# A change to a kernel

A Trainium2 kernel in raw Bass. Each change is traced through the code before it is run; then its result is given, and at the end why.

## The inputs

From the reference program:

~~~python
kernel_name = 'mk_pixart_resid_d1_seqx_r4_7ef65d'
~~~

The reference program's inputs, by name, type and shape:

~~~text
x: float32 [16, 128, 256]
ctx_1024: float32 [16, 128, 256]
cond_1024: float32 [16, 256]
L0_xcond_ln1_w: float32 [256]
L0_xcond_ln1_b: float32 [256]
L0_xcond_ln2_w: float32 [256]
L0_xcond_ln2_b: float32 [256]
L0_xcond_Wq: float32 [1024, 256]
L0_xcond_Wkv: float32 [2048, 256]
L0_xcond_Wo: float32 [256, 1024]
L0_ffn_router_DE: float32 [256, 8]
L0_ffn_w1_eDF: float32 [8, 256, 704]
L0_ffn_w3_eDF: float32 [8, 256, 704]
L0_ffn_w2_eFD: float32 [8, 704, 256]
L0_ffn_ws1_DF: float32 [256, 704]
L0_ffn_ws3_DF: float32 [256, 704]
L0_ffn_ws2_FD: float32 [704, 256]
~~~

## The kernel

This version passes the check below. Parts that the changes do not touch are left out, as marked.

~~~python
from contextlib import ExitStack
import concourse.bass as bass
from concourse import mybir
FP32 = mybir.dt.float32
FP32R = mybir.dt.float32r
I32 = mybir.dt.int32
ALU = mybir.AluOpType
ACT = mybir.ActivationFunctionType
AX = mybir.AxisListType
NB = 16
P = 128
D = 256
KD = D // 128
NH = 16
DH = 64
INNER = NH * DH
NP = NH // 2
KC = INNER // 128
KEYS = 2 * P
HP = NP // 2
LOOPS = (NB - 4) // 2
EPS = 1e-5
QSCALE = 1.0 / DH ** 0.5
NE = 8
F = 704
FT = (F + 127) // 128
FM = (FT - 1) * 128
FL = F - FM
TOK = NB * P
NT = TOK // P + NE - 1
DI = D + 1
NOBODY = 2.0 * TOK
GT = 512
NG = TOK // GT
AHEAD = GT // P
assert AHEAD + 2 * FT == NB
UNIT = [("q", 0, 0), ("k", 0, 0), ("k", 1, 0), ("v", 0, 0), ("v", 0, 1),
        ("q", 1, 0), ("k", 2, 0), ("k", 3, 0), ("v", 1, 0), ("v", 1, 1)]
NU = len(UNIT)
OWN = [slice(0, DH), slice(DH, 2 * DH)]
LOS = sum(u[0] != "v" for u in UNIT)
KUNIT, QUNIT = ([k for k, u in enumerate(UNIT) if u[0] == kind] for kind in "kq")
def fwidth(f):
    return FL if f == FT - 1 else 128
def build(nc, a, out):
    ctx = ExitStack()
    with ctx:
        def dram(name, shape):
            return nc.dram_tensor(name, shape, FP32, kind="Internal").ap()
        def sb(name, shape, dt=FP32):
            return ctx.enter_context(nc.sbuf_tensor(name, shape, dt))
        mem = {
# ... lines 53 to 57 left out
            "PS": ctx.enter_context(nc.psum_tensor("PS", [128, 8, 512], FP32)),
# ... lines 59 to 63 left out
def attention_part(nc, a, mem):
    C, IDENT, PS, base = mem["C"], mem["IDENT"], mem["PS"], mem["base"]
    WS13, WS2 = mem["WS13"], mem["WS2"]
    ctx = ExitStack()
    with ctx:
        def sb(name, shape, dt=FP32):
            return ctx.enter_context(nc.sbuf_tensor(name, shape, dt))
        def sem(name):
            return ctx.enter_context(nc.semaphore(name))
        WQ = sb("WQ", [128, KD, INNER])
        STAGE = sb("STAGE", [128, 2, KD * INNER])
        WKVH = sb("WKVH", [128, KD, 2 * INNER], FP32R)
        WKVL = sb("WKVL", [128, KD, 2 * INNER], FP32R)
        WOH = sb("WOH", [128, KC, D], FP32R)
        WOL = sb("WOL", [128, KC, D], FP32R)
        LNP = sb("LNP", [128, 4, KD])
        COND = sb("COND", [128, KD, NB])
        LATA = sb("LATA", [128, KD, NB])
        LATC = sb("LATC", [128, KD, NB])
        AFF = sb("AFF", [128, 2, KD])
        CN = sb("CN", [128, D])
        XN = sb("XN", [128, D])
        ST = sb("ST", [128, 4, 6])
        MV = sb("MV", [128, 4, 2])
        VE = sb("VE", [128, 4])
        RS = sb("RS", [128, 4])
        MHALF = sb("MHALF", [128, 2])
        EPST = sb("EPST", [128, 2])
        RC = sb("RC", [128, D])
        RX = sb("RX", [128, D])
        RR = sb("RR", [128, D])
        X2 = sb("X2", [128, D])
        ZERO = sb("ZERO", [128, DI])
        KVF = [sb(f"KVF{i}", [128, KD, KEYS]) for i in range(2)]
        KVH = [sb(f"KVH{i}", [128, KD, KEYS], FP32R) for i in range(2)]
        KVL = [sb(f"KVL{i}", [128, KD, KEYS], FP32R) for i in range(2)]
        KT = sb("KT", [128, 2, NP, KEYS], FP32R)
        QT = sb("QT", [128, 2, NP, P], FP32R)
        QTL = sb("QTL", [128, NP, P], FP32R)
        V = sb("V", [128, 2, INNER])
        PR = [sb(f"PR{i}", [128, 2, KEYS]) for i in range(2)]
        PT = [sb(f"PT{i}", [128, 4, P]) for i in range(2)]
        NMX = sb("NMX", [128, 2, 2])
        SUM = sb("SUM", [128, 2, 2])
        RINV = sb("RINV", [128, 2, 2])
        OTH = sb("OTH", [128, KC, P], FP32R)
        OTL = sb("OTL", [128, KC, P], FP32R)
        PROJ = [0, 1]
        LG = 2
        PTB = [4, 5]
        OB = 6
        MISC = 7
        d_small = sem("d_small")
        d_rows = sem("d_rows")
        d_rr = sem("d_rr")
        d_wq = sem("d_wq")
        d_wk = sem("d_wk")
        d_wv = sem("d_wv")
        d_wo = sem("d_wo")
        d_w2 = sem("d_w2")
        d_w13 = [sem(f"d_w13_{k}") for k in range(KD)]
        d_rt = sem("d_rt")
        d_x1 = sem("d_x1")
        d_zero = sem("d_zero")
        p_const = sem("p_const")
        p_ident = sem("p_ident")
        p_wo = sem("p_wo")
        p_woh = sem("p_woh")
        p_wsh = sem("p_wsh")
        p_wsl = sem("p_wsl")
        a_kv_hi = sem("a_kv_hi")
        v_kv_lo = sem("v_kv_lo")
        v_cond = sem("v_cond")
        v_aff = sem("v_aff")
        v_st = sem("v_st")
        v_mv = sem("v_mv")
        p_ve = sem("p_ve")
        p_rs = sem("p_rs")
        v_xn1 = sem("v_xn1")
        v_xn = sem("v_xn")
        v_st2 = sem("v_st2")
        v_mv2 = sem("v_mv2")
        p_ve2 = sem("p_ve2")
        p_rs2 = sem("p_rs2")
        t_in = sem("t_in")
        v_kvf = sem("v_kvf")
        a_kvh = sem("a_kvh")
        p_kvl = sem("p_kvl")
        t_unit = sem("t_unit")
        a_unit = sem("a_unit")
        v_unit = sem("v_unit")
        t_lg = sem("t_lg")
        v_mx = sem("v_mx")
        a_exp = sem("a_exp")
        v_rinv = sem("v_rinv")
        v_pr = sem("v_pr")
        t_pt = sem("t_pt")
        a_pt = sem("a_pt")
# ... lines 162 to 173 left out
        def _(sp):
            def one(t, n):
                return t[n] if isinstance(n, int) else t[bass.ds(n, 1), :, :].rearrange("a p d -> (a p) d")
            def load_rows(n):
                if not isinstance(n, int) or n:
                    sp.wait_ge(v_xn1, n)
                sp.dma_start(RC[:, :], one(a["ctx"], n)).then_inc(d_rows, 16)
                sp.dma_start(RX[:, :], one(a["x"], n)).then_inc(d_rows, 16)
            def load_residual(n):
                if not isinstance(n, int) or n:
                    sp.wait_ge(v_res, n)
                sp.dma_start(RR[:, :], one(a["x"], n)).then_inc(d_rr, 16)
# ... lines 186 to 201 left out
            sp.dma_start(mem["RT"][:, :, :], a["router"].rearrange("(k p) e -> p k e", p=128)).then_inc(d_rt, 16)
            sp.wait_ge(p_const, 4)
            for t in range(NT):
                sp.dma_start(mem["xs"][t * P:(t + 1) * P, :], ZERO[:, :]).then_inc(d_zero, 16)
            def load_w13(k):
                sp.dma_start(STAGE[:, k, 0:2 * F], a["ws13"][:, k, :]).then_inc(d_w13[k], 16)
            def store_sum(n):
                sp.wait_ge(v_res, n + 1)
                dst = base[P * n:P * (n + 1), :] if isinstance(n, int) else base[bass.ds(n * P, P), :]
                sp.dma_start(dst, X2[:, :]).then_inc(d_x1, 16)
            with sp.Fori(1, NB - 2) as n:
                load_rows(n + 2)
# ... lines 214 to 227 left out
        def _(pool):
            pool.memset(MHALF[:, :], -0.5).then_inc(p_const, 1)
            pool.memset(ZERO[:, 0:D], 0.0).then_inc(p_const, 1)
            pool.memset(ZERO[:, D:DI], NOBODY).then_inc(p_const, 1)
            pool.memset(EPST[:, :], EPS).then_inc(p_const, 1)
            pool.memset(IDENT[:, :], 0.0).then_inc(p_ident, 1)
            pool.wait_ge(p_ident, 1)
            pool.affine_select(out=IDENT[:, :], in_=IDENT[:, :], compare_op=ALU.not_equal, fill=1.0,
                               base=0, pattern=[[-1, 128]], channel_multiplier=1).then_inc(p_ident, 1)
            pool.wait_ge(p_const, 4)
            def rstd(lo, n, var_ready, ve_sem, done, count):
                pool.wait_ge(var_ready, count)
                pool.tensor_tensor(VE[:, lo:lo + n], MV[:, lo:lo + n, 1], EPST[:, 0:n], ALU.add).then_inc(ve_sem, 1)
                pool.wait_ge(ve_sem, count)
                pool.tensor_tensor(RS[:, lo:lo + n], VE[:, lo:lo + n], MHALF[:, 0:n], ALU.pow).then_inc(done, 1)
            def kv_lo(n, par):
                pool.wait_ge(a_kvh, n + 1)
                pool.tensor_tensor(KVL[par][:, :, :], KVF[par][:, :, :], KVH[par][:, :, :].bitcast(FP32),
                                   ALU.subtract).then_inc(p_kvl, 1)
            def norms(n):
                rstd(0, 2, v_mv, p_ve, p_rs, n + 1)
                rstd(2, 1, v_mv2, p_ve2, p_rs2, n + 1)
            def batch(b, par, first=False, following=True, norm=True):
                if following:
                    kv_lo(b + 1, 1 - par)
                if norm:
                    norms(b + 2)
                if not first:
                    rstd(3, 1, v_mv3, p_ve3, p_rs3, b)
            def split(hi, lo, src, hi_done, lo_done, n):
                pool.tensor_copy(hi, src).then_inc(hi_done, 1)
                pool.wait_ge(hi_done, n)
                return pool.tensor_tensor(lo, src, hi.bitcast(FP32), ALU.subtract)
            norms(0)
            kv_lo(0, 0)
# ... lines 263 to 274 left out
            split(WS2[0][0:FL, FT - 1, :], WS2[1][0:FL, FT - 1, :], w2[0:FL, FT - 1, :], p_wsh, p_wsl, 2)\
                .then_inc(p_wsl, 1)
            batch(NB - 2, 0, norm=False)
            pool.wait_ge(d_w13[0], 16)
            split(WS13[0][:, 0, :], WS13[1][:, 0, :], STAGE[:, 0, 0:2 * F], p_wsh, p_wsl, 3).then_inc(p_wsl, 1)
            batch(NB - 1, 1, following=False, norm=False)
            pool.wait_ge(d_w13[1], 16)
            split(WS13[0][:, 1, :], WS13[1][:, 1, :], STAGE[:, 1, 0:2 * F], p_wsh, p_wsl, 4).then_inc(p_wsl, 1)
            rstd(3, 1, v_mv3, p_ve3, p_rs3, NB)
        def row(t, b):
            return t[:, b, 0:D] if isinstance(b, int) else t[:, bass.ds(b, 1), 0:D].rearrange("p a d -> p (a d)")
        def col(t, b):
            return t[:, :, b] if isinstance(b, int) else t[:, :, bass.ds(b, 1)].rearrange("p k a -> p (k a)")
        @block.scalar
        def _(act):
            def kv_hi(n, par):
                act.wait_ge(v_kvf, n + 1)
                act.activation(KVH[par][:, :, :], KVF[par][:, :, :], ACT.Copy).then_inc(a_kvh, 1)
            def unit(n, k):
                kind, i, tile = UNIT[k]
                act.wait_ge(t_unit, NU * n + k + 1)
                src = PS[:, PROJ[k % 2], :]
                later = not isinstance(n, int) or n > 0
                if kind == "q":
                    if later:
                        act.wait_ge(t_lg, NP * (n - 1) + HP * (i + 1))
                    part = slice(HP * i, HP * (i + 1))
                    for own in range(2):
                        for to in range(2):
                            last = act.activation(QT[OWN[to], own, part, :],
                                                  src[OWN[own], :].rearrange("p (j q) -> p j q", j=HP),
                                                  ACT.Copy, scale=QSCALE)
                    last.then_inc(a_unit, 1)
                elif kind == "k":
                    if later:
                        act.wait_ge(t_lg, NP * (n - 1) + 2 * (i + 1))
                    for own in range(2):
                        last = act.activation(KT[OWN[own], own, 2 * i:2 * i + 2, :],
                                              src[OWN[own], :].rearrange("p (j q) -> p j q", j=2), ACT.Copy)
                    last.then_inc(a_unit, 1)
                else:
                    if later:
                        act.wait_ge(t_pv, NP * (n - 1) + HP * (i + 1))
                    act.activation(V[:, tile, 512 * i:512 * (i + 1)], src, ACT.Copy).then_inc(a_unit, 1)
            def exps(b, j):
                for h in range(2):
                    if h == 0:
                        act.wait_ge(v_mx, NP * b + j + 1)
                        if not (isinstance(b, int) and NP * b + j < 2):
                            act.wait_ge(t_pt, NP * b + j - 1)
                    act.activation(PR[j % 2][:, h, :], PS[:, LG + h, 0:KEYS], ACT.Exp, bias=NMX[:, j % 2, h:h + 1],
                                   accum_out=SUM[:, j % 2, h:h + 1]).then_inc(a_exp, 1)
            def copy_pt(b, j):
                act.wait_ge(t_pt, NP * b + j + 1)
                if not (isinstance(b, int) and NP * b + j < 2):
                    act.wait_ge(t_pv, NP * b + j - 1)
                act.activation(PT[j % 2][:, :, :], PS[:, PTB[j % 2], :].rearrange("p (c q) -> p c q", c=4),
                               ACT.Copy).then_inc(a_pt, 1)
            def o_hi(b, half):
                act.wait_ge(t_pv, NP * b + HP * (half + 1))
                if half == 0 and not (isinstance(b, int) and b == 0):
                    act.wait_ge(t_wo, b)
                act.activation(OTH[:, HP * half:HP * half + HP, :], PS[:, OB, :].rearrange("p (j q) -> p j q", j=HP),
                               ACT.Copy).then_inc(a_oh, 1)
            def batch(b, par, first=False, last=False):
                for j in range(NP):
                    exps(b, j)
                    for n, k in filler(b, j, last, False):
                        unit(n, k)
                    if j == 1 and not first:
                        o_hi(b - 1, 1)
                    if j == HP + 1:
                        o_hi(b, 0)
                    if j == 2 and not last:
                        kv_hi(b + 1, 1 - par)
                    for n, k in filler(b, j, last, True):
                        unit(n, k)
                    if not first or j > 0:
                        copy_pt(*at(b, j - 1))
            for half, ready in ((0, d_wk), (1, d_wv)):
                act.wait_ge(ready, 16)
                act.activation(WKVH[:, :, INNER * half:INNER * (half + 1)],
# ... lines 357 to 372 left out
        def _(dve):
            def norm_stats(n):
                dve.wait_ge(d_rows, 32 * (n + 1))
                dve.bn_stats(ST[:, 0, :], RC[:, :])
                dve.bn_stats(ST[:, 1, :], RX[:, :]).then_inc(v_st, 1)
                dve.wait_ge(v_st, n + 1)
                dve.nop(nofuse=True)
                dve.bn_aggr(MV[:, 0, :], ST[:, 0, :])
                dve.bn_aggr(MV[:, 1, :], ST[:, 1, :]).then_inc(v_mv, 1)
            def norm_rows(n, guard=True):
                dve.wait_ge(p_rs, n + 1)
                if guard:
                    dve.wait_ge(t_in, n)
                dve.tensor_scalar(CN[:, :], RC[:, :], MV[:, 0, 0:1], RS[:, 0:1], ALU.subtract, ALU.mult)
                dve.tensor_scalar(XN[:, :], RX[:, :], MV[:, 1, 0:1], RS[:, 1:2], ALU.subtract, ALU.mult)\
                   .then_inc(v_xn1, 1)
                dve.wait_ge(v_xn1, n + 1)
                dve.bn_stats(ST[:, 2, :], XN[:, :]).then_inc(v_st2, 1)
                dve.wait_ge(v_st2, n + 1)
                dve.nop(nofuse=True)
                dve.bn_aggr(MV[:, 2, :], ST[:, 2, :]).then_inc(v_mv2, 1)
            def norm_again(n):
                dve.tensor_copy(AFF[:, 0, :], col(LATA, n))
                dve.tensor_copy(AFF[:, 1, :], col(LATC, n)).then_inc(v_aff, 1)
                dve.wait_ge(p_rs2, n + 1)
                dve.tensor_scalar(XN[:, :], XN[:, :], MV[:, 2, 0:1], RS[:, 2:3], ALU.subtract, ALU.mult)\
                   .then_inc(v_xn, 1)
            def modulate(n, par):
                dve.wait_ge(t_in, n + 1)
                dve.wait_ge(v_aff, n + 1)
                if not isinstance(n, int) or n > 1:
                    dve.wait_ge(p_kvl, n - 1)
                for k in range(KD):
                    src = PS[:, MISC, KEYS * k:KEYS * (k + 1)]
                    dve.tensor_scalar(KVF[par][:, k, 0:P], src[:, 0:P], LNP[:, 0, k:k + 1], LNP[:, 1, k:k + 1],
                                      ALU.mult, ALU.add)
                    last = dve.tensor_scalar(KVF[par][:, k, P:KEYS], src[:, P:KEYS], AFF[:, 0, k:k + 1],
                                             AFF[:, 1, k:k + 1], ALU.mult, ALU.add)
                last.then_inc(v_kvf, 1)
            def unit_lo(n, k):
                kind, i, _ = UNIT[k]
                src = PS[:, PROJ[k % 2], :]
                dve.wait_ge(a_unit, NU * n + k + 1)
                if kind == "q":
                    part = slice(HP * i, HP * (i + 1))
                    for own in range(2):
                        last = dve.scalar_tensor_tensor(
                            QTL[OWN[own], part, :], src[OWN[own], :].rearrange("p (j q) -> p j q", j=HP), QSCALE,
                            QT[OWN[own], own, part, :].bitcast(FP32), ALU.mult, ALU.subtract)
                    last.then_inc(v_unit, 1)
                elif kind == "k":
                    part = slice(2 * i, 2 * i + 2)
                    for own in range(2):
                        last = dve.tensor_tensor(KT[OWN[1 - own], own, part, :],
                                                 src[OWN[own], :].rearrange("p (j q) -> p j q", j=2),
                                                 KT[OWN[own], own, part, :].bitcast(FP32), ALU.subtract)
                    last.then_inc(v_unit, 1)
            def row_max(b, j):
                dve.wait_ge(t_lg, NP * b + j + 1)
                if not (isinstance(b, int) and NP * b + j < 2):
                    dve.wait_ge(a_exp, 2 * (NP * b + j - 1))
                dve.tensor_reduce(NMX[:, j % 2, :], PS[:, LG:LG + 2, 0:KEYS], AX.X, ALU.max, negate=True)\
                   .then_inc(v_mx, 1)
            def normalise(b, j):
                for h in range(2):
                    n = 2 * (NP * b + j) + h + 1
                    dve.wait_ge(a_exp, n)
                    dve.reciprocal(RINV[:, j % 2, h:h + 1], SUM[:, j % 2, h:h + 1]).then_inc(v_rinv, 1)
                    dve.wait_ge(v_rinv, n)
                    last = dve.tensor_scalar(PR[j % 2][:, h, :], PR[j % 2][:, h, :], RINV[:, j % 2, h:h + 1], None,
                                             ALU.mult)
                last.then_inc(v_pr, 1)
            def o_lo(b, half):
                dve.wait_ge(a_oh, 2 * b + half + 1)
                lo, hi = HP * half, HP * half + HP
                dve.tensor_tensor(OTL[:, lo:hi, :], PS[:, OB, :].rearrange("p (j q) -> p j q", j=HP),
                                  OTH[:, lo:hi, :].bitcast(FP32), ALU.subtract).then_inc(v_ol, 1)
            def residual(b):
                dve.wait_ge(t_wo, b + 1)
                dve.wait_ge(d_rr, 16 * (b + 1))
                if not isinstance(b, int) or b:
                    dve.wait_ge(d_x1, 16 * b)
                dve.tensor_tensor(X2[:, :], PS[:, MISC, 0:D], RR[:, :], ALU.add).then_inc(v_res, 1)
                dve.wait_ge(v_res, b + 1)
                dve.bn_stats(ST[:, 3, :], X2[:, :]).then_inc(v_st3, 1)
                dve.wait_ge(v_st3, b + 1)
                dve.nop(nofuse=True)
                dve.bn_aggr(MV[:, 3, :], ST[:, 3, :]).then_inc(v_mv3, 1)
            def expert_input(b):
                dve.wait_ge(p_rs3, b + 1)
                dve.tensor_scalar(row(C, b), X2[:, :], MV[:, 3, 0:1], RS[:, 3:4], ALU.subtract, ALU.mult)\
                   .then_inc(v_x2, 1)
            def batch(b, par, first=False, following=True, norm=True):
                for j in range(NP):
                    row_max(b, j)
                    for n, k in filler(b, j - 1, not following, True):
                        unit_lo(n, k)
                    if j == 2 and following:
                        modulate(b + 1, 1 - par)
                    if norm and j in (3, 4, 6):
                        {3: norm_stats, 4: norm_rows, 6: norm_again}[j](b + 2)
                    if j == 7 and not first:
                        residual(b - 1)
                    normalise(b, j)
                    for n, k in filler(b, j, not following, False):
                        unit_lo(n, k)
                    if j == 1 and not first:
                        o_lo(b - 1, 1)
                    if j == HP + 1:
                        o_lo(b, 0)
                    if j == 7 and not first:
                        expert_input(b - 1)
            norm_stats(0)
            dve.wait_ge(d_small, 16 * 2)
            dve.tensor_scalar(LATA[:, :, :], COND[:, :, :], 1.0, None, ALU.add).then_inc(v_cond, 1)
            dve.wait_ge(v_cond, 1)
            for k in range(KD):
                dve.tensor_scalar(LATC[:, k, :], LATA[:, k, :], LNP[:, 3, k:k + 1], None, ALU.mult).then_inc(v_cond, 1)
            dve.wait_ge(v_cond, 3)
            for k in range(KD):
                dve.tensor_scalar(LATA[:, k, :], LATA[:, k, :], LNP[:, 2, k:k + 1], None, ALU.mult)
            dve.tensor_tensor(LATC[:, :, :], LATC[:, :, :], COND[:, :, :], ALU.add).then_inc(v_cond, 1)
            dve.wait_ge(v_cond, 4)
            norm_rows(0, guard=False)
            norm_again(0)
            modulate(0, 0)
            for half in range(2):
                dve.wait_ge(a_kv_hi, half + 1)
                part = slice(INNER * half, INNER * (half + 1))
                dve.tensor_tensor(WKVL[:, :, part], STAGE[:, half, :].rearrange("p (k e) -> p k e", k=KD),
                                  WKVH[:, :, part].bitcast(FP32), ALU.subtract).then_inc(v_kv_lo, 1)
                if half == 0:
                    unit_lo(0, 0)
            for k in range(1, NU // 2):
                unit_lo(0, k)
            norm_stats(1)
            norm_rows(1)
            norm_again(1)
            batch(0, 0, first=True)
            with dve.Fori(0, LOOPS) as i:
                batch(2 * i + 1, 1)
                batch(2 * i + 2, 0)
            batch(NB - 3, 1)
            batch(NB - 2, 0, norm=False)
            batch(NB - 1, 1, following=False, norm=False)
            o_lo(NB - 1, 1)
            residual(NB - 1)
            expert_input(NB - 1)
        @block.tensor
        def _(pe):
            def transpose_inputs(n):
                pe.wait_ge(v_xn, n + 1)
                for k in range(KD):
                    for i, src in enumerate((CN, XN)):
                        last = pe.transpose(PS[:, MISC, KEYS * k + P * i:KEYS * k + P * (i + 1)],
                                            src[:, 128 * k:128 * (k + 1)], IDENT[:, :])
                last.then_inc(t_in, 1)
            def split3(dst, stat, mov, steps, begin=True, end=True):
                todo = [(k, s, m) for k in steps for s, m in ((0, 0), (0, 1), (1, 0))]
                for n, (k, s, m) in enumerate(todo):
                    last = pe.matmul(dst, stat(s, k), mov(m, k), start=begin and n == 0,
                                     stop=end and n == len(todo) - 1)
                return last
# ... lines 536 to 538 left out
            def unit(n, k, par):
                kind, i, tile = UNIT[k]
                kv = (KVH[par], KVL[par])
                dst = PS[:, PROJ[k % 2], :]
                if not isinstance(n, int) or NU * n + k > 1:
                    before, pk = (n, k - 2) if k > 1 else (n - 1, k + NU - 2)
                    if UNIT[pk][0] == "v":
                        pe.wait_ge(a_unit, NU * before + pk + 1)
                    else:
                        pe.wait_ge(v_unit, lo_count(before, pk))
                if kind == "q":
                    if i == 0:
                        pe.wait_ge(v_kvf, n + 1)
                    for j in range(HP):
                        e = 128 * (HP * i + j)
                        for c in range(KD):
                            last = pe.matmul(dst[:, P * j:P * (j + 1)], WQ[:, c, e:e + 128], KVF[par][:, c, P:KEYS],
                                             start=c == 0, stop=c == KD - 1)
                elif kind == "k":
                    if i == 0:
                        pe.wait_ge(a_kvh, n + 1)
                        pe.wait_ge(p_kvl, n + 1)
                    for j in range(2):
                        e = 128 * (2 * i + j)
                        last = split3(dst[:, KEYS * j:KEYS * (j + 1)], lambda s, c: wkv[s][:, c, e:e + 128],
                                      lambda m, c: kv[m][:, c, :], range(KD))
                else:
                    e = INNER + 512 * i
                    last = split3(dst, lambda s, c: kv[s][:, c, P * tile:P * (tile + 1)],
                                  lambda m, c: wkv[m][:, c, e:e + 512], range(KD))
                last.then_inc(t_unit, 1)
            def logits(b, j):
                pe.wait_ge(v_unit, lo_count(b, max(KUNIT[j // 2], QUNIT[j // HP])))
                if not (isinstance(b, int) and NP * b + j < 1):
                    pe.wait_ge(a_exp, 2 * (NP * b + j))
                for h in range(2):
                    pe.matmul(PS[:, LG + h, 0:KEYS], QT[:, h, j, :], KT[:, h, j, :], start=True, stop=False)
                for h in range(2):
                    last = pe.matmul(PS[:, LG + h, 0:KEYS], QTL[OWN[h], j, :], KT[OWN[h], h, j, :],
                                     start=False, stop=True)
                last.then_inc(t_lg, 1)
            def transpose_probs(b, j):
                pe.wait_ge(v_pr, NP * b + j + 1)
                if not (isinstance(b, int) and NP * b + j < 2):
                    pe.wait_ge(a_pt, NP * b + j - 1)
                for h in range(2):
                    for t in range(2):
                        c = 2 * h + t
                        last = pe.transpose(PS[:, PTB[j % 2], P * c:P * (c + 1)], PR[j % 2][:, h, P * t:P * (t + 1)],
                                            IDENT[:, :])
                last.then_inc(t_pt, 1)
            def times_v(b, j):
                pe.wait_ge(a_unit, NU * b + (NU if j >= HP else NU // 2))
                pe.wait_ge(a_pt, NP * b + j + 1)
                if j % HP == 0 and not (isinstance(b, int) and b == 0 and j == 0):
                    pe.wait_ge(v_ol, 2 * b + j // HP)
                for t in range(2):
                    for h in range(2):
                        e = 128 * j + DH * h
                        last = pe.matmul(PS[DH * h:DH * (h + 1), OB, P * (j % HP):P * (j % HP + 1)],
                                         V[:, t, e:e + DH], PT[j % 2][:, 2 * h + t, :],
                                         start=t == 0, stop=t == 1)
                last.then_inc(t_pv, 1)
            def output_projection(b, half):
                pe.wait_ge(v_ol, 2 * b + 2)
                pe.wait_ge(v_kvf, min(b + 3, NB) if isinstance(b, int) else b + 3)
                last = split3(PS[:, MISC, 0:D], lambda s, c: oT[s][:, c, :], lambda m, c: wo[m][:, c, :],
                              range(HP * half, HP * half + HP), begin=half == 0, end=half == 1)
                if half == 1:
                    last.then_inc(t_wo, 1)
            def batch(b, par, first=False, last=False):
                for j in range(NP):
                    logits(b, j)
                    if j == 2 and not last:
                        transpose_inputs(b + 1)
                    if j == HP + 1 and not first:
                        output_projection(b - 1, 1)
                    for n, k in filler(b, j, last, False):
                        unit(n, k, par if k >= NU // 2 else 1 - par)
                    if not first or j > 1:
                        times_v(*at(b, j - 2))
                    if j == 3 and not first:
                        output_projection(b - 1, 0)
                    for n, k in filler(b, j, last, True):
                        unit(n, k, par if k >= NU // 2 else 1 - par)
                    if not first or j > 0:
                        transpose_probs(*at(b, j - 1))
            pe.wait_ge(p_ident, 2)
            transpose_inputs(0)
            pe.wait_ge(d_wq, 16)
            for k in range(NU // 2):
                if k == 1:
                    pe.wait_ge(v_kv_lo, 1)
                if k == 3:
                    pe.wait_ge(v_kv_lo, 2)
                unit(0, k, 0)
            batch(0, 0, first=True)
            pe.wait_ge(p_wo, 1)
            with pe.Fori(0, LOOPS) as i:
                batch(2 * i + 1, 1)
                batch(2 * i + 2, 0)
            batch(NB - 3, 1)
            batch(NB - 2, 0)
            batch(NB - 1, 1, last=True)
            times_v(NB - 1, NP - 2)
            transpose_probs(NB - 1, NP - 1)
            times_v(NB - 1, NP - 1)
            for half in range(2):
                output_projection(NB - 1, half)
def filler(b, j, last, behind):
    if last:
        ks = [] if behind or j > 4 else [NU // 2 + j]
    else:
        ks = ({1: [7], 5: [11], 6: [13]} if behind else {0: [5], 1: [6], 2: [8], 3: [9], 4: [10], 6: [12], 7: [14]})\
            .get(j, [])
    return [(b, k) if k < NU else (b + 1, k - NU) for k in ks]
def at(b, j):
    return (b, j) if j >= 0 else (b - 1, NP + j)
def between(f):
    return range(AHEAD + 2 * f, AHEAD + 2 * f + 2) if f >= 0 else range(0)
def lo_count(n, k):
    return LOS * n + sum(UNIT[i][0] != "v" for i in range(k + 1))
def load_w2(sp, dst, tiles, last, done):
    sp.dma_start(dst[:, 0:FT - 1, :], tiles).then_inc(done, 16)
    sp.dma_start(dst[0:FL, FT - 1, :], last).then_inc(done, 16)
def experts_part(nc, a, mem, out):
    C, IDENT, PS, RT = mem["C"], mem["IDENT"], mem["PS"], mem["RT"]
    WS13, WS2, xs, base = mem["WS13"], mem["WS2"], mem["xs"], mem["base"]
    ctx = ExitStack()
    with ctx:
        def sb(name, shape, dt=FP32):
            return ctx.enter_context(nc.sbuf_tensor(name, shape, dt))
        def sem(name):
            return ctx.enter_context(nc.semaphore(name))
        X = sb("X", [128, NB, D])
        W13 = [sb(f"W13_{i}", [128, KD, 2 * F]) for i in range(2)]
        W2 = [sb(f"W2_{i}", [128, FT, D]) for i in range(2)]
        XTF = [sb(f"XTF{i}", [128, KD, P]) for i in range(2)]
        XT = [sb(f"XT{p}", [128, KD, TOK], FP32R) for p in "HL"]
        MIDF = [sb(f"MIDF{i}", [128, GT]) for i in range(2)]
        MID = [sb(f"MID{p}", [128, FT, GT], FP32R) for p in "HL"]
        SC = sb("SC", [128, NB, NE])
        BEST = sb("BEST", [128, NB])
        ONE = sb("ONE", [128, NB, NE])
        CAND = sb("CAND", [128, NB, NE])
        IDX = sb("IDX", [128, NB])
        IOTA_I = sb("IOTA_I", [128, NE + NE * NB + NT * NE + NB], I32)
        IOTA = sb("IOTA", [128, NE + NE * NB + NT * NE + NB])
        UPPER = sb("UPPER", [128, 128])
        ONES = sb("ONES", [128, 128])
        GATE = sb("GATE", [128, NB])
        RANK = sb("RANK", [128, NB, NE])
        CNT = [sb(f"CNT{i}", [128, NB + 1, NE]) for i in range(2)]
        NTE = sb("NTE", [128, NE])
        HIT = sb("HIT", [128, NE, NB])
        ENDT = sb("ENDT", [128, NE + 1])
        OWN = sb("OWN", [128, NT, NE])
        ETF = sb("ETF", [128, NT])
        ETI = sb("ETI", [1, NT], I32)
        POSF = sb("POSF", [128, NB])
        POSI = sb("POSI", [128, NB], I32)
        XS = [sb(f"XS{i}", [128, DI]) for i in range(2)]
        WHO = sb("WHO", [128, NT], I32)
        XST = [sb(f"XST{i}", [128, KD, P]) for i in range(2)]
        SIL = sb("SIL", [128, FT * P])
        MRT = [sb(f"MRT{i}", [128, FT * P]) for i in range(2)]
        YS = [sb(f"YS{i}", [128, D]) for i in range(2)]
        BASE = [sb(f"BASE{i}", [128, D]) for i in range(2)]
        TRB = [0, 1]
        RTB = 2
        HB = [(3, 4), (5, 6)]
        OUTB = [7, 0]
        EH = [0, 3]
        EX = 6
        EY = 7
# ... lines 714 to 752 left out
        def hidden_of(par):
            return PS[:, EH[par]:EH[par] + 3, :].rearrange("p b f -> p (b f)")
        def lhs13(w, k, i):
            lo = FM if i == 2 * (FT - 1) else 128 * i if i < FT - 1 else F + FL + 128 * (i - FT + 1)
            return w[:, k, lo:lo + 128]
        def tile_rows(t, n):
            return t[n * P:(n + 1) * P, :] if isinstance(n, int) else t[bass.ds(n * P, P), :]
        @block.sync
        def _(sp):
            def expert_of(t):
                return sp.value_load(ETI[0:1, t:t + 1] if isinstance(t, int) else ETI[0:1, bass.ds(t, 1)],
                                     min_val=0, max_val=NE - 1)
            def load_hidden(t, par, first=False):
                e = expert_of(t)
                if not first:
                    sp.wait_ge(t_eh, t - 1)
                sp.dma_start(W13[par][:, :, :], a["w13"][bass.ds(e, 1), :, :, :].rearrange("a p k f -> p (a k) f"))\
                  .then_inc(d_w13[par], 16)
            def load_output(t, par, first=False):
                e = expert_of(t)
                if not first:
                    sp.wait_ge(t_ey, t - 1)
                load_w2(sp, W2[par], a["w2"][bass.ds(e, 1), :, :, :].rearrange("a p k d -> p (a k) d"),
                        a["w2_last"][bass.ds(e, 1), :, :].rearrange("a p d -> (a p) d"), d_w2[par])
# ... lines 777 to 797 left out
        def _(pool):
# ... lines 799 to 809 left out
            def x_lo(t, par):
                pool.wait_ge(a_xth, t + 1)
                dst = XT[1][:, :, t * P:(t + 1) * P] if isinstance(t, int) else XT[1][:, :, bass.ds(t * P, P)]
                hi = XT[0][:, :, t * P:(t + 1) * P] if isinstance(t, int) else XT[0][:, :, bass.ds(t * P, P)]
                pool.tensor_tensor(dst, XTF[par][:, :, :], hi.bitcast(FP32), ALU.subtract).then_inc(p_xtl, 1)
            with pool.Fori(0, NB // 2) as i:
                x_lo(2 * i, 0)
# ... lines 817 to 829 left out
            def gather_base(t):
                pool.wait_ge(a_who, t + 1)
                if t >= 2:
                    pool.wait_ge(v_ey, t - 1)
                pool.indirect_dma_start(out=BASE[t % 2][:, :], out_offset=None, in_=base,
                                        in_offset=bass.IndirectOffsetOnAxis(ap=WHO[:, t:t + 1], axis=0),
                                        bounds_check=TOK - 1, oob_is_err=False).then_inc(d_base[t % 2], 16)
            gather_base(0)
            for t in range(NT):
# ... lines 839 to 841 left out
                pool.indirect_dma_start(out=out, out_offset=bass.IndirectOffsetOnAxis(ap=WHO[:, t:t + 1], axis=0),
                                        in_=YS[t % 2][:, :], in_offset=None,
                                        bounds_check=TOK - 1, oob_is_err=False).then_inc(d_y[t % 2], 16)
            for par in range(2):
                pool.wait_ge(d_y[par], 16 * ((NT + 1 - par) // 2))
        @block.scalar
        def _(act):
            def x_hi(t, par, free=True):
                act.wait_ge(t_xt, t + 1)
                if free:
                    act.wait_ge(p_xtl, t - 1)
                    act.wait_ge(t_sc, t - 1)
                act.activation(XTF[par][:, :, :], PS[:, TRB[par], 0:KD * P].rearrange("p (k q) -> p k q", k=KD),
                               ACT.Copy).then_inc(a_xtf, 1)
                act.wait_ge(a_xtf, t + 1)
                dst = XT[0][:, :, t * P:(t + 1) * P] if isinstance(t, int) else XT[0][:, :, bass.ds(t * P, P)]
                act.activation(dst, XTF[par][:, :, :], ACT.Copy).then_inc(a_xth, 1)
            for t in range(AHEAD):
                x_hi(t, t % 2, free=t > 1)
            def shared_act(g, f):
                w = fwidth(f)
                n = FT * g + f
                act.wait_ge(t_h, n + 1)
                act.activation(SIL[0:w, 0:GT], PS[0:w, HB[f % 2][0], :], ACT.Silu).then_inc(a_sil, 1)
                act.wait_ge(v_mid, n + 1)
                if f == 0 and not (isinstance(g, int) and g == 0):
                    act.wait_ge(t_so, 4 * g)
                act.activation(MID[0][0:w, f, :], MIDF[f % 2][0:w, :], ACT.Copy).then_inc(a_midh, 1)
# ... lines 870 to 873 left out
            act.wait_ge(v_rt, 2)
            act.activation(GATE[:, :], BEST[:, :], ACT.Exp, scale=-1.0).then_inc(a_gate, 1)
            with act.Fori(1, NG) as g:
                for f in range(FT):
                    shared_act(g, f)
            def copy_x(t, par, free=True, load=True):
                act.wait_ge(t_ex, t + 1)
                if free:
                    act.wait_ge(t_eh, t - 1)
                act.activation(XST[par][:, :, :], PS[:, EX, 0:KD * P].rearrange("p (k q) -> p k q", k=KD),
                               ACT.Copy).then_inc(a_ex, 1)
                act.activation(WHO[:, t:t + 1] if isinstance(t, int) else WHO[:, bass.ds(t, 1)],
                               XS[par][:, D:DI], ACT.Copy).then_inc(a_who, 1)
                if load:
                    act.wait_ge(a_who, t + 1)
                    act.dma_start(XS[par][:, :], tile_rows(xs, t + 2)).then_inc(d_xs[par], 16)
            def routed_act(t, par, copy_next):
                if copy_next:
                    copy_x(t + 1, 1 - par, free=not (isinstance(t, int) and t == 0),
                           load=not (isinstance(t, int) and t + 3 >= NT))
                act.wait_ge(t_eh, t + 1)
                if not (isinstance(t, int) and t == 0):
                    act.wait_ge(v_em, t)
                h = hidden_of(par)
                act.activation(SIL[:, 0:FM], h[:, 0:FM], ACT.Silu)
                act.activation(SIL[0:FL, FM:FM + P], h[0:FL, 2 * FM:2 * FM + P], ACT.Silu).then_inc(a_es, 1)
            copy_x(0, 0, free=False)
            routed_act(0, 0, True)
            with act.Fori(0, (NT - 5) // 2) as i:
# ... lines 903 to 906 left out
            routed_act(NT - 2, 1, True)
            routed_act(NT - 1, 0, False)
        @block.vector
        def _(dve):
            done = [0]
            def step(ins):
                done[0] += 1
                ins.then_inc(v_rt, 1)
                dve.wait_ge(v_rt, done[0])
            def over_tiles(t):
                return t.rearrange("p (a e) -> p a e", a=1).to_broadcast([128, NB, NE])
# ... lines 918 to 920 left out
            def choose_experts():
                dve.wait_ge(t_sc, NB)
                scores = PS[:, RTB, 0:NB * NE].rearrange("p (b e) -> p b e", b=NB)
                dve.tensor_copy(SC[:, :, :], scores)
                step(dve.tensor_reduce(BEST[:, :], scores, AX.X, ALU.max))
                best = BEST[:, :].rearrange("p (b a) -> p b a", a=1).to_broadcast([128, NB, NE])
                step(dve.tensor_tensor(CAND[:, :, :], SC[:, :, :], best, ALU.is_lt))
                experts = over_tiles(IOTA[:, 0:NE])
                step(dve.tensor_scalar(CAND[:, :, :], CAND[:, :, :], float(NE), None, ALU.mult))
                step(dve.tensor_tensor(CAND[:, :, :], CAND[:, :, :], experts, ALU.add))
                step(dve.tensor_reduce(IDX[:, :], CAND[:, :, :], AX.X, ALU.min))
                idx = IDX[:, :].rearrange("p (b a) -> p b a", a=1).to_broadcast([128, NB, NE])
                step(dve.tensor_tensor(ONE[:, :, :], experts, idx, ALU.is_equal))
            def place_tokens():
# ... lines 935 to 944 left out
                while ahead < NB:
                    src, dst = CNT[now], CNT[1 - now]
                    dve.tensor_copy(dst[:, 1:ahead + 1, :], src[:, 1:ahead + 1, :])
                    step(dve.tensor_tensor(dst[:, ahead + 1:, :], src[:, ahead + 1:, :], src[:, 1:NB + 1 - ahead, :],
                                           ALU.add))
                    now, ahead = 1 - now, 2 * ahead
                cnt = CNT[now]
                total = cnt[:, NB, :].rearrange("p (e a) -> p e a", a=1).to_broadcast([128, NE, NB])
                step(dve.tensor_tensor(HIT[:, :, :], IOTA[:, NE:NE + NE * NB].rearrange("p (e j) -> p e j", e=NE),
                                       total, ALU.is_lt))
                step(dve.tensor_reduce(NTE[:, :], HIT[:, :, :], AX.X, ALU.add))
                step(dve.memset(ENDT[:, 0:1], 0.0))
                for e in range(NE):
# ... lines 958 to 961 left out
                step(dve.tensor_tensor(RANK[:, :, :], RANK[:, :, :], ONE[:, :, :], ALU.mult))
                step(dve.tensor_reduce(POSF[:, :], RANK[:, :, :], AX.X, ALU.add))
                dve.tensor_copy(POSI[:, :], POSF[:, :]).then_inc(v_pos, 1)
                ends = ENDT[:, 1:NE + 1].rearrange("p (a e) -> p a e", a=1).to_broadcast([128, NT, NE])
                tiles = IOTA[:, NE + NE * NB:NE + NE * NB + NT * NE].rearrange("p (t e) -> p t e", t=NT)
                step(dve.tensor_tensor(OWN[:, :, :], tiles, ends, ALU.is_ge))
                step(dve.tensor_reduce(ETF[:, :], OWN[:, :, 0:NE - 1], AX.X, ALU.add))
                dve.tensor_copy(ETI[:, :], ETF[0:1, :]).then_inc(v_et, 1)
            def hidden(g, f):
                n = FT * g + f
                w = fwidth(f)
                dve.wait_ge(a_sil, n + 1)
                gate = PS[:, HB[f % 2][1], :] if w == 128 else PS[FL:2 * FL, HB[f % 2][0], :]
                dve.tensor_tensor(MIDF[f % 2][0:w, :], gate, SIL[0:w, 0:GT], ALU.mult)\
                   .then_inc(v_mid, 1)
            def add_shared(g, q):
                dve.wait_ge(t_so, 4 * g + q + 1)
                b = 4 * g + q
                row = X[:, b, :] if isinstance(b, int) else X[:, bass.ds(b, 1), :].rearrange("p a d -> p (a d)")
                dve.tensor_tensor(row, PS[:, OUTB[q % 2], 0:D], row, ALU.add).then_inc(v_so, 1)
            def mid_lo(g, f):
                dve.wait_ge(a_midh, FT * g + f + 1)
                w = fwidth(f)
                dve.tensor_tensor(MID[1][0:w, f, :], MIDF[f % 2][0:w, :], MID[0][0:w, f, :].bitcast(FP32),
                                  ALU.subtract).then_inc(v_midl, 1)
            def shared_group(g, place=False):
                for f in range(FT):
                    hidden(g, f)
                    if f == 0:
                        for q in range(4):
                            add_shared(g - 1, q)
                    mid_lo(g, f)
                    if f == 0 and place:
                        place_tokens()
# ... lines 996 to 1005 left out
            def gate_hidden(t, par):
                dve.wait_ge(a_es, t + 1)
                if not (isinstance(t, int) and t < 2):
                    dve.wait_ge(t_ey, t - 1)
                h = hidden_of(par)
                dve.tensor_tensor(MRT[par][:, 0:FM], h[:, FM:2 * FM], SIL[:, 0:FM], ALU.mult)
                dve.tensor_tensor(MRT[par][0:FL, FM:FM + P], h[FL:2 * FL, 2 * FM:2 * FM + P], SIL[0:FL, FM:FM + P],
                                  ALU.mult).then_inc(v_em, 1)
            def output(t, par, n):
                dve.wait_ge(t_ey, t + 1)
                dve.wait_ge(d_base[par], 16 * (n + 1))
                if not (isinstance(t, int) and t < 2):
                    dve.wait_ge(d_y[par], 16 * n)
                dve.tensor_tensor(YS[par][:, :], PS[:, EY, 0:D], BASE[par][:, :], ALU.add).then_inc(v_ey, 1)
# ... lines 1020 to 1030 left out
        def _(pe):
            def tr_x(t, par, free=True):
                if free:
                    pe.wait_ge(a_xtf, t - 1)
                for k in range(KD):
                    src = C[:, t, 128 * k:128 * (k + 1)] if isinstance(t, int) else \
                        C[:, bass.ds(t, 1), 128 * k:128 * (k + 1)].rearrange("p a d -> p (a d)")
                    last = pe.transpose(PS[:, TRB[par], P * k:P * (k + 1)], src, IDENT[:, :])
                last.then_inc(t_xt, 1)
            def score(t, par):
                pe.wait_ge(a_xtf, t + 1)
                dst = PS[:, RTB, NE * t:NE * (t + 1)]
                for k in range(KD):
                    last = pe.matmul(dst, XTF[par][:, k, :], RT[:, k, :], start=k == 0, stop=k == KD - 1)
                last.then_inc(t_sc, 1)
            for t in range(AHEAD + 1):
                if t < AHEAD:
                    tr_x(t, t % 2, free=t > 1)
                if t:
                    score(t - 1, (t - 1) % 2)
            def split3(dst, stat, mov, steps):
                todo = [(k, s, m) for k in range(steps) for s, m in ((0, 0), (0, 1), (1, 0))]
                for n, (k, s, m) in enumerate(todo):
                    last = pe.matmul(dst, stat(s, k), mov(m, k), start=n == 0, stop=n == len(todo) - 1)
                return last
            def shared_hidden(g, f):
                n = FT * g + f
                if not (isinstance(n, int) and n < 2):
                    pe.wait_ge(v_mid, n - 1)
                for i in range(2 if f < FT - 1 else 1):
                    c = (FT - 1) * i + f if f < FT - 1 else 2 * (FT - 1)
                    last = split3(PS[:, HB[f % 2][i], :], lambda s, k: lhs13(WS13[s], k, c),
                                  lambda m, k: XT[m][:, k, GT * g:GT * (g + 1)] if isinstance(g, int) else
                                  XT[m][:, k, bass.ds(g * GT, GT)], KD)
                last.then_inc(t_h, 1)
            def shared_out(g):
                pe.wait_ge(v_midl, FT * (g + 1))
                for q in range(4):
                    if not (isinstance(g, int) and 4 * g + q < 2):
                        pe.wait_ge(v_so, 4 * g + q - 1)
                    todo = [(f, s, m) for f in range(FT) for s, m in ((0, 0), (0, 1), (1, 0))]
                    for n, (f, s, m) in enumerate(todo):
                        w = fwidth(f)
                        last = pe.matmul(PS[:, OUTB[q % 2], 0:D], MID[s][0:w, f, P * q:P * (q + 1)],
                                         WS2[m][0:w, f, :], start=n == 0, stop=n == len(todo) - 1)
                    last.then_inc(t_so, 1)
# ... lines 1077 to 1083 left out
            for t in between(FT - 1):
                score(t, t % 2)
            def shared_group(g, ranks=False):
                shared_hidden(g, 0)
                if ranks:
# ... lines 1089 to 1102 left out
            def ex(t, par):
                pe.wait_ge(d_xs[par], 16 * (t // 2 + 1) if isinstance(t, int) else 8 * (t - par) + 16)
                if isinstance(t, int) and t == 0:
                    pe.wait_ge(v_mid, FT * NG)
                else:
                    pe.wait_ge(a_ex, t)
                for k in range(KD):
                    last = pe.transpose(PS[:, EX, P * k:P * (k + 1)], XS[par][:, 128 * k:128 * (k + 1)], IDENT[:, :])
                last.then_inc(t_ex, 1)
            def eh(t, par):
                pe.wait_ge(a_ex, t + 1)
                pe.wait_ge(d_w13[par], 16 * (t // 2 + 1) if isinstance(t, int) else 8 * (t - par) + 16)
                if not (isinstance(t, int) and t < 2):
                    pe.wait_ge(v_em, t - 1)
                h = hidden_of(par)
                for c in range(2 * FT - 1):
                    for k in range(KD):
                        last = pe.matmul(h[:, P * c:P * (c + 1)], lhs13(W13[par], k, c), XST[par][:, k, :],
                                         start=k == 0, stop=k == KD - 1)
                last.then_inc(t_eh, 1)
# ... lines 1123 to 1134 left out
            def routed(t, par, following=True):
                if following:
                    ex(t + 1, 1 - par)
                eh(t, par)
                ey(t - 1, 1 - par)
# ... lines 1140 to 1146 left out
            routed(NT - 2, 1)
            routed(NT - 1, 0, following=False)
            ey(NT - 1, 0)
def kernel(x, ctx_1024, cond_1024, L0_xcond_ln1_w, L0_xcond_ln1_b, L0_xcond_ln2_w, L0_xcond_ln2_b, L0_xcond_Wq,
# ... lines 1151 to 1155 left out
    def on_partitions(v):
        v = np.asarray(v)
        return np.moveaxis(v.reshape(v.shape[:-1] + (KD, 128)), -1, 0)
    def hidden_columns(w1, w3):
        w1, w3 = np.asarray(w1), np.asarray(w3)
        w = np.concatenate([w1, w3[..., FM:], w3[..., :FM]], axis=-1)
        return np.swapaxes(w.reshape(w.shape[:-2] + (KD, 128, 2 * F)), -3, -2)
    def hidden_rows(w2):
        w2 = np.asarray(w2)
        return np.swapaxes(w2[..., :FM, :].reshape(w2.shape[:-2] + (FT - 1, 128, D)), -3, -2), w2[..., FM:, :]
# ... lines 1166 to 1173 left out
    }
    nc = bacc.Bacc("TRN2", target_bir_lowering=False, num_devices=1)
    arrays, aps = {}, {}
    for name, value in given.items():
        value = np.ascontiguousarray(value)
        arrays[f"in_{name}"] = value
        aps[name] = nc.dram_tensor(f"in_{name}", value.shape, mybir.dt.from_np(value.dtype), kind="ExternalInput").ap()
    result = nc.dram_tensor("out_x", (NB, P, D), FP32, kind="ExternalOutput").ap()
# ... lines 1182 to 1185 left out
~~~

## The check

Each version is built for the chip and then run in the instruction-level simulator with its race detector on. The run must end, and the outputs must be finite and agree with the reference within bounds. A version can fail by a data race, a semaphore race, a deadlock, NaN or inf, wrong values, a read of memory that it has not written, or a refusal by the build. The simulator fills memory that was never written with NaN and refuses most reads of bytes that still belong to an earlier tile.

## Change 1, to the kernel above

~~~diff
--- before.py
+++ after.py
@@ -109,7 +109,7 @@
         OTH = sb("OTH", [128, KC, P], FP32R)
         OTL = sb("OTL", [128, KC, P], FP32R)
         PROJ = [0, 1]
-        LG = 2
+        LG = [2, 3]
         PTB = [4, 5]
         OB = 6
         MISC = 7
@@ -322,7 +322,7 @@
                         act.wait_ge(v_mx, NP * b + j + 1)
                         if not (isinstance(b, int) and NP * b + j < 2):
                             act.wait_ge(t_pt, NP * b + j - 1)
-                    act.activation(PR[j % 2][:, h, :], PS[:, LG + h, 0:KEYS], ACT.Exp, bias=NMX[:, j % 2, h:h + 1],
+                    act.activation(PR[j % 2][:, h, :], PS[:, LG[j % 2], KEYS * h:KEYS * (h + 1)], ACT.Exp, bias=NMX[:, j % 2, h:h + 1],
                                    accum_out=SUM[:, j % 2, h:h + 1]).then_inc(a_exp, 1)
             def copy_pt(b, j):
                 act.wait_ge(t_pt, NP * b + j + 1)
@@ -431,7 +431,8 @@
                 dve.wait_ge(t_lg, NP * b + j + 1)
                 if not (isinstance(b, int) and NP * b + j < 2):
                     dve.wait_ge(a_exp, 2 * (NP * b + j - 1))
-                dve.tensor_reduce(NMX[:, j % 2, :], PS[:, LG:LG + 2, 0:KEYS], AX.X, ALU.max, negate=True)\
+                dve.tensor_reduce(NMX[:, j % 2, :], PS[:, LG[j % 2], :].rearrange("p (h k) -> p h k", h=2), AX.X,
+                                  ALU.max, negate=True)\
                    .then_inc(v_mx, 1)
             def normalise(b, j):
                 for h in range(2):
@@ -569,13 +570,12 @@
                 last.then_inc(t_unit, 1)
             def logits(b, j):
                 pe.wait_ge(v_unit, lo_count(b, max(KUNIT[j // 2], QUNIT[j // HP])))
-                if not (isinstance(b, int) and NP * b + j < 1):
-                    pe.wait_ge(a_exp, 2 * (NP * b + j))
+                if not (isinstance(b, int) and NP * b + j < 2):
+                    pe.wait_ge(a_exp, 2 * (NP * b + j - 1))
                 for h in range(2):
-                    pe.matmul(PS[:, LG + h, 0:KEYS], QT[:, h, j, :], KT[:, h, j, :], start=True, stop=False)
-                for h in range(2):
-                    last = pe.matmul(PS[:, LG + h, 0:KEYS], QTL[OWN[h], j, :], KT[OWN[h], h, j, :],
-                                     start=False, stop=True)
+                    dst = PS[:, LG[j % 2], KEYS * h:KEYS * (h + 1)]
+                    pe.matmul(dst, QT[:, h, j, :], KT[:, h, j, :], start=True, stop=False)
+                    last = pe.matmul(dst, QTL[OWN[h], j, :], KT[OWN[h], h, j, :], start=False, stop=True)
                 last.then_inc(t_lg, 1)
             def transpose_probs(b, j):
                 pe.wait_ge(v_pr, NP * b + j + 1)
~~~

### Trace

1. The hunks in order.
 - `LG = [2, 3]`: the constant becomes a list of banks 2 and 3, indexed by the parity of j instead of by head.
 - `exps`: the ACT read moves from `PS[:, LG + h, 0:KEYS]` to `PS[:, LG[j % 2], KEYS * h:KEYS * (h + 1)]`.
 - `row_max`: the DVE input becomes one bank viewed as `(h k)` with h=2; the waits are unchanged.
 - `logits` guard: from `< 1` and `2 * (NP * b + j)` to `< 2` and `2 * (NP * b + j - 1)` on `a_exp`.
 - `logits` body: two loops over h become one, so the order is QT h0, QTL h0, QT h1, QTL h1, all into one bank.

2. Shapes and names. KEYS is 256, so h=0 takes columns 0:256 and h=1 takes 256:512, exactly the 512 fp32 of a bank. The rearranged view is [128, 2, 256], and a reduce along X gives [128, 2], the shape of `NMX[:, j % 2, :]`. Both halves are written before `t_lg` counts. The printed uses of `LG` are exps, row_max and logits, and all three were changed. PROJ is 0 and 1, PTB 4 and 5, OB 6, MISC 7, so bank 3 is taken by nothing else here.

3. Accumulation bits. Does the `start=True` of h=1 damage h=0? The Trainium skill's PSUM page says that `first_mm` clears the bits, not the data, over the whole 2 KiB bank on the written quadrants. With the old loop order in one bank, the h=1 start would fall between the start and the add of h=0, and the QTL add would overwrite. In the new order QT h0 starts, QTL h0 adds with the bits set, and only then does QT h1 start. The h=0 group is complete and its data stays. QTL h1 finds its own columns set by QT h1 and adds. The reordered loop closes this.

4. Row tiles. QTL reads `OWN[0]` = partitions 0:64 for h=0 and `OWN[1]` = 64:128 for h=1. These are different row tiles, and the same PSUM page warns that two TensorE writes from different row tiles into one bank and quadrant collide. Formerly the two QTL matmuls were adjacent but in banks 2 and 3. Now they share a bank. Are they adjacent? Between them stands `pe.matmul(dst, QT[:, h, j, :], ...)` for h=1, which contracts all 128 partitions and therefore uses every row group that either half uses. It shares rows 0:64 with QTL h0 and rows 64:128 with QTL h1, so neither neighbouring pair is made of disjoint row tiles. The next logits begin with another full-height matmul, in the other bank. No two disjoint row tiles meet in this bank back to back.

5. The weakened wait, by numbers. Each j gives two `a_exp` increments.
 - (0,0) and (0,1): no wait; banks 2 and 3 are fresh.
 - (0,2): `a_exp >= 2`, so both exps of (0,0), the last readers of bank 2, are done.
 - (0,3): `a_exp >= 4`, so the exps of (0,1) on bank 3 are done.
 - Middle, (5,0): `a_exp >= 2*39 = 78`, items 0..38 done, and item 38 is (4,6), bank 2. Correct, since NP = 8 keeps parity across batches.
 - Last, (15,7): item 127 waits for 252, items 0..125 done, and 125 is (15,5), bank 3.
 The DVE reader is covered too: exps of an item wait `v_mx` for that item, so `a_exp` implies that row_max has read the bank.

6. Bank conflicts among engines. PE may write item m+1 while DVE and ACT work on item m: opposite banks. DVE runs row_max(m+1) only behind normalise(m), which needs both exps(m), and the banks are opposite. For the same item, exps wait `v_mx >= NP*b+j+1`, and row_max waits `t_lg`. ACT is the only reader after that. Closed by those three waits.

7. NMX, SUM and PR. Can the earlier logits make them overrun? row_max still waits `a_exp >= 2*(NP*b+j-1)` before writing NMX of the same parity. exps still wait `t_pt >= NP*b+j-1`; transpose_probs of item m-2 waited `v_pr`, which follows normalise's reads of SUM and its writes of PR. The guards stand without the PE wait.

8. Does anything lean on the old, stronger wait? MISC is the place to look. transpose_inputs(b+1) at j=2 of batch b writes MISC, which residual(b-2) read at DVE j=7 of batch b-1. Its own wait, `v_xn >= b+2`, comes from norm_again(b+1) at j=6 of that batch, before the residual, so it does not cover it. Logits (b,2) now wait only for exps of (b,0). Those needed `v_mx` of (b,0), which DVE issues after the residual, and residual itself waits `v_res` after its MISC read. Also transpose_probs(b,0), issued at j=1, waits `v_pr` of (b,0). Ordered.

9. The other MISC writer: output_projection(b-1, 0) at j=3 waits `v_kvf >= b+2`, so modulate(b+1) has read MISC. In batch 15 the `min` gives 16, satisfied in batch 14 at j=2, earlier than residual(13) at j=7 there. The other wait, `v_ol >= 30`, is o_lo(14,1) in batch 15, later on DVE. Closed.

10. QT, KT and QTL reuse. ACT waits `t_lg` before overwriting, for example `NP*(n-1)+HP*(i+1)`; unit_lo waits `a_unit` behind that. `t_lg` sits on the last of the four matmuls, and the Trainium skill's TensorE page has matmuls complete in program order, so all four reads are over. PROJ, OB and PTB have waits of their own on `v_unit` or `a_unit`, `v_ol` and `a_pt`; none used `a_exp`.

11. Deadlock and semaphores. One wait became lower and no wait was added; issue order between blocks is the same, so any progress that was possible remains. `a_exp` is incremented by ACT alone, in order, so no wait can be met by a different producer.

12. Hand-over to the experts: bank 2 (RTB) and bank 3 (HB) are written again there by PE. PE's last attention steps wait `v_pr` of (15,7), which follows the exps of items 126 and 127 on those banks. The left-out line between the parts is not needed for this.

13. Weighing: no fault was found. The riskiest access is the second `start=True` in a bank that already holds the first head's logits, together with the two row halves there; the per-head order QT then QTL closes both. The relaxed `a_exp` count matches the parity. The forecast is a pass.

Verdict before the run: it passes the check (chance of passing: 90 in 100).

### Result

The version failed with a data race.

~~~text
PsumBankConflict: PSUM bank conflict (core 0): PE WRITE(PS) and the earlier PE WRITE(PS) both use PSUM bank 2, partitions 0-31, and nothing orders them: the earlier instruction is PE instruction #50 and engine PE is only synchronized with PE instructions through #36. PSUM collision: two Tensor Engine matmuls from different row tiles (stationary operands at SBUF partitions 0 and 64, tiling mode 64x128) write the same PSUM bank quadrant (partitions 0-127 and 0-127) without ordering. The PE array runs different row tiles of one tiling mode concurrently; on trn2 this is NRT error 1004 (PSUM_COLLISION) at 4 or more fp32 columns per matmul and silently wrong sums at 1-2 columns.
Prior Instruction I-2236 :  PE Matmult out=[dt.float32@PS_set+1024:[[4096, 128], [1, 256]]] in=[dt.float32r@KT_set:[[4096, 64], [1, 256]], dt.float32r@QTL_set:[[1024, 64], [1, 128]]] start_tensor_calc=False stop_tensor_calc=True tile_size=(64, 128) tile_position=(0, 0) 
Current Instruction I-2238 :  PE Matmult out=[dt.float32@PS_set+1280:[[4096, 128], [1, 256]]] in=[dt.float32r@KT_set+264192:[[4096, 64], [1, 256]], dt.float32r@QTL_set+65536:[[1024, 64], [1, 128]]] start_tensor_calc=False stop_tensor_calc=True tile_size=(64, 128) tile_position=(64, 0)  update:S[t_lg]++1
~~~

## Trying a fix

The message names the two `QTL` matmuls of item (0,0), I-2236 and I-2238: stationary operands at partitions 0 and 64, outputs at +1024 and +1280, both in bank 2. The earlier one is PE #50, while PE is synchronized with itself only through #36. `LG = [2, 3]` indexed by `j % 2` set this off; formerly the heads wrote banks 2 and 3. Step 4 saw the pair but took the full-height `QT` matmul between them for an order; queue position supplies none. The repair can make PE wait for head 0's completed `QTL` write before head 1's. All eight banks are in use, so a semaphore serves better than another bank. Items two apart are already ordered through `a_exp`. No other printed site pairs row tiles this way.

~~~diff
--- before.py
+++ after.py
@@ -154,4 +154,5 @@
         v_unit = sem("v_unit")
         t_lg = sem("t_lg")
+        t_ql = sem("t_ql")
         v_mx = sem("v_mx")
         a_exp = sem("a_exp")
@@ -576,5 +577,9 @@
                     dst = PS[:, LG[j % 2], KEYS * h:KEYS * (h + 1)]
                     pe.matmul(dst, QT[:, h, j, :], KT[:, h, j, :], start=True, stop=False)
+                    if h == 1:
+                        pe.wait_ge(t_ql, NP * b + j + 1)
                     last = pe.matmul(dst, QTL[OWN[h], j, :], KT[OWN[h], h, j, :], start=False, stop=True)
+                    if h == 0:
+                        last.then_inc(t_ql, 1)
                 last.then_inc(t_lg, 1)
             def transpose_probs(b, j):
~~~

Item m raises `t_ql` to m + 1 on head 0's `QTL` matmul, and head 1's waits for that count, so the two row tiles are ordered. The increment precedes the wait in PE's own order, so no deadlock follows, and later increments come after the wait. The accumulation order and `t_lg` stay unchanged. One more semaphore is small against the 256 on the core, of which some are reserved. The remaining risk is a second fault of the relaxed `a_exp` wait, which the steps on reuse make unlikely. Chance of passing: 90 in 100.

The patched version passed the check.

The pass confirms that ordering head 0's `QTL` matmul before head 1's clears the reported race and that no other fault stops this version, which was not run on a chip. `t_ql` cures the fault, and the parity banks and the lower `a_exp` count stay. It gives up any overlap of the two `QTL` matmuls within an item; head 1's `QT` matmul still stands ahead of the wait.

## Why change 1 failed

The Trainium skill's PSUM page gives the rule: column tiles may share a bank at the same time, row tiles may not, and software must synchronize them. Disjoint columns of the bank do not help. Before the change, `PS[:, LG + h, 0:KEYS]` gave each row tile its own bank. Harm on a chip is not shown here: no version was run on one, and a full-height matmul stands between the two row tiles.

The trace in hindsight. Step 4 went wrong. It quoted the right warning and then closed on "neither neighbouring pair is made of disjoint row tiles". That assumed, without support, that sharing rows with a matmul in between orders the two half-height ones. Matmuls complete in program order, as step 10 says, but by the message the PE array runs different row tiles of one tiling mode concurrently. The question to ask was which wait stands between the two `QTL` matmuls, and the code had none.

Step 6 asked about bank conflicts between different engines, so PE against PE rested on step 4 alone, and step 13 repeated that closure. Step 3, on the accumulation bits, and the counts in step 5 hold: 78 for (5,0) and 252 for (15,7). The MISC orders in steps 8 and 9 also recount correctly.

To carry over. When a change packs outputs into one PSUM bank, list the start partition and height of each matmul's operands: two different row tiles of one tiling mode writing one bank and quadrant need a real synchronization, and another matmul between them does not satisfy this checker.
